# Loading of the second MoE layer's expert weights: issuing engine, split into parts, and pacing

A Trainium2 kernel in raw Bass, reviewed for correctness before it was run.

## The reference

~~~python
import numpy as np
import jax
import jax.numpy as jnp
def _softmax(x, axis=-1):
    return jax.nn.softmax(x, axis=axis)
def _gelu(x):
    return jax.nn.gelu(x, approximate=True)
def _silu(x):
    return jax.nn.silu(x)
def _sigmoid(x):
    return jax.nn.sigmoid(x)
def _layernorm(x, axis=-1, eps=1e-05):
    m = jnp.mean(x, axis=axis, keepdims=True)
    v = jnp.var(x, axis=axis, keepdims=True)
    return (x - m) / jnp.sqrt(v + eps)
def _scatter_add(tgt, idx, src, axis=0):
    return tgt.at[idx].add(src)
def _segment_sum(src, seg, n):
    return jax.ops.segment_sum(src, seg, n)
kernel_name = 'mk_flamingo_gated_d2_seqx_r8_5a418d'
def setup_inputs(seed: int=0):
    np.random.seed(seed)
    _w = jnp.asarray
    def _rec_inputs():
        import jax
        import jax.numpy as jnp
        _rk = jax.random.key(seed)
        x = -0.0002928 + 1 * jax.random.normal(jax.random.fold_in(_rk, 1), (64, 64, 128), jnp.float32)
        _lenS = 64 - jax.random.randint(jax.random.fold_in(_rk, 7), (64,), 0, max(1, 64 // 4) + 1, jnp.int32)
        _lenS2 = 64 - jax.random.randint(jax.random.fold_in(_rk, 8), (64,), 0, max(1, 64 // 4) + 1, jnp.int32)
        _ctx_1024P = jax.random.normal(jax.random.fold_in(_rk, 11), (64, 16, 128), jnp.float32)
        _ctx_1024c = jax.random.dirichlet(jax.random.fold_in(_rk, 511), 0.3 * jnp.ones((16,), jnp.float32), (64, 64))
        _ctx_1024t = jnp.einsum('bsk,bkd->bsd', _ctx_1024c, _ctx_1024P)
        _ctx_1024t = _ctx_1024t * jax.lax.rsqrt(jnp.mean(jnp.square(_ctx_1024t)) + 1e-12) * 0.953939
        ctx_1024 = -1.39393e-06 + 0.999914 * (_ctx_1024t + 0.3 * jax.random.normal(jax.random.fold_in(_rk, 611), (64, 64, 128), jnp.float32))
        _validS = jnp.arange(64)[None, :] < _lenS[:, None]
        _validS2 = jnp.arange(64)[None, :] < _lenS2[:, None]
        _causal = jnp.tril(jnp.ones((64, 64), dtype=bool))
        mask_BxSxS2_ik1 = jnp.where(jnp.broadcast_to(_validS2[:, None, :], (64, 64, 64)), 1, 0).astype(jnp.int32)
        _g = jax.random.normal(jax.random.fold_in(_rk, 9001), (2, 2), jnp.float32)
        _g = jnp.sign(_g) * jnp.maximum(jnp.abs(_g), 1.0) + (_g == 0) * 1.0
        g_xattn = _g[0]
        g_ffn = _g[1]
        return (x, ctx_1024, mask_BxSxS2_ik1, g_xattn, g_ffn)
    x, ctx_1024, mask_BxSxS2_ik1, g_xattn, g_ffn = _rec_inputs()
    def _L0_xattn_setup():
        import jax, jax.numpy as jnp
        import numpy as np
        H = 16
        D_MODEL = 128
        D_K = D_MODEL // H
        key = jax.random.key(seed)
        ks = jax.random.split(key, 12)
        B, S = (2, 256)
        scale = 1.0 / np.sqrt(D_MODEL)
        inp = {'query': jax.random.normal(ks[0], (B, S, D_MODEL), jnp.float32), 'key': jax.random.normal(ks[1], (B, S, D_MODEL), jnp.float32), 'value': jax.random.normal(ks[2], (B, S, D_MODEL), jnp.float32), 'mask': jax.random.randint(ks[3], (B, S, S), 0, 2, jnp.int32), 'w_q': jax.random.normal(ks[4], (D_MODEL, D_MODEL), jnp.float32) * scale, 'b_q': jnp.zeros((D_MODEL,), jnp.float32), 'w_k': jax.random.normal(ks[5], (D_MODEL, D_MODEL), jnp.float32) * scale, 'b_k': jnp.zeros((D_MODEL,), jnp.float32), 'w_v': jax.random.normal(ks[6], (D_MODEL, D_MODEL), jnp.float32) * scale, 'b_v': jnp.zeros((D_MODEL,), jnp.float32), 'w_o': jax.random.normal(ks[7], (D_MODEL, D_MODEL), jnp.float32) * scale, 'b_o': jnp.zeros((D_MODEL,), jnp.float32)}
        return inp
    _L0_xattn_all = _L0_xattn_setup()
    _L0_xattn_in = {k: v for k, v in _L0_xattn_all.items() if k in ('w_q', 'b_q', 'w_k', 'b_k', 'w_v', 'b_v', 'w_o', 'b_o')}
    del _L0_xattn_all
    def _L0_ffn_setup():
        import jax, jax.numpy as jnp
        import numpy as np
        DIM, HIDDEN, E = (128, 512, 8)
        B, L = (2, 256)
        key = jax.random.key(seed)
        ks = jax.random.split(key, 6)
        s_in = 1.0 / np.sqrt(DIM)
        s_h = 1.0 / np.sqrt(HIDDEN)
        return {'x': jax.random.normal(ks[0], (B, L, DIM), dtype=jnp.float32), 'Wg': jax.random.uniform(ks[1], (E, DIM), jnp.float32, -s_in, s_in), 'W1': jax.random.uniform(ks[2], (E, DIM, HIDDEN), jnp.float32, -s_in, s_in), 'b1': jax.random.uniform(ks[3], (E, HIDDEN), jnp.float32, -s_in, s_in), 'W2': jax.random.uniform(ks[4], (E, HIDDEN, DIM), jnp.float32, -s_h, s_h), 'b2': jax.random.uniform(ks[5], (E, DIM), jnp.float32, -s_h, s_h)}
    _L0_ffn_all = _L0_ffn_setup()
    _L0_ffn_in = {k: v for k, v in _L0_ffn_all.items() if k in ('Wg', 'W1', 'b1', 'W2', 'b2')}
    del _L0_ffn_all
    def _L1_xattn_setup():
        import jax, jax.numpy as jnp
        import numpy as np
        B, S, D, H = (2, 256, 128, 16)
        key = jax.random.key(seed)
        ks = jax.random.split(key, 7)
        scale_in = (6.0 / (D + 3 * D)) ** 0.5
        scale_out = (6.0 / (D + D)) ** 0.5
        return {'query': jax.random.normal(ks[0], (B, S, D), jnp.float32), 'key': jax.random.normal(ks[1], (B, S, D), jnp.float32), 'value': jax.random.normal(ks[2], (B, S, D), jnp.float32), 'in_proj_weight': jax.random.uniform(ks[3], (D, 3 * D), jnp.float32, -scale_in, scale_in), 'in_proj_bias': jnp.zeros((3 * D,), jnp.float32), 'out_proj_weight': jax.random.uniform(ks[4], (D, D), jnp.float32, -scale_out, scale_out), 'out_proj_bias': jnp.zeros((D,), jnp.float32), 'num_heads': H}
    _L1_xattn_all = _L1_xattn_setup()
    _L1_xattn_in = {k: v for k, v in _L1_xattn_all.items() if k in ('in_proj_weight', 'in_proj_bias', 'out_proj_weight', 'out_proj_bias')}
    del _L1_xattn_all
    def _L1_ffn_setup():
        import jax, jax.numpy as jnp
        import numpy as np
        E = 16
        K = 2
        LOAD = 1.0
        def _dispatch(xb, pb, cap):
            T, C = xb.shape
            top_k_probs, ei = jax.lax.top_k(pb, K)
            flat = ei.swapaxes(0, 1).ravel()
            one_hot = jax.nn.one_hot(flat, E, dtype=jnp.int32)
            pos = jnp.cumsum(one_hot, axis=0) * one_hot
            pos = pos.reshape(K, T, E).swapaxes(0, 1)
            pos = jnp.max(pos, axis=-1) - 1
            ei2 = flat.reshape(K, T).swapaxes(0, 1)
            xr = jnp.repeat(xb, K, axis=0)
            buf = jnp.zeros((E, cap, C), xb.dtype)
            buf = buf.at[ei2.ravel(), pos.ravel()].set(xr, mode='drop')
            return (top_k_probs, pos, ei2, buf)
        def _collect(eo_b, ei_b, pos_b, tk_b):
            out = eo_b[ei_b, pos_b]
            return jnp.sum(tk_b[..., None] * out, axis=1)
        key = jax.random.key(seed)
        k1, k2, k3, k4, k5 = jax.random.split(key, 5)
        B, T, C, H = (8, 512, 128, 64)
        n_layer = 12
        x = jax.random.normal(k1, (B, T, C), dtype=jnp.float32)
        w_router = jax.random.normal(k2, (C, E), dtype=jnp.float32) * 0.02
        w_fc = jax.random.normal(k3, (E, C, H), dtype=jnp.float32) * 0.02
        w_gate = jax.random.normal(k4, (E, C, H), dtype=jnp.float32) * 0.02
        w_proj = jax.random.normal(k5, (E, H, C), dtype=jnp.float32) * (0.02 * (2 * n_layer) ** (-0.5))
        return {'x': x, 'w_router': w_router, 'w_fc': w_fc, 'w_gate': w_gate, 'w_proj': w_proj}
    _L1_ffn_all = _L1_ffn_setup()
    _L1_ffn_in = {k: v for k, v in _L1_ffn_all.items() if k in ('w_router', 'w_fc', 'w_gate', 'w_proj')}
    del _L1_ffn_all
    return {'x': x, 'ctx_1024': ctx_1024, 'mask_BxSxS2_ik1': mask_BxSxS2_ik1, 'g_xattn': g_xattn, 'g_ffn': g_ffn, 'L0_xattn_w_q': _L0_xattn_in['w_q'], 'L0_xattn_b_q': _L0_xattn_in['b_q'], 'L0_xattn_w_k': _L0_xattn_in['w_k'], 'L0_xattn_b_k': _L0_xattn_in['b_k'], 'L0_xattn_w_v': _L0_xattn_in['w_v'], 'L0_xattn_b_v': _L0_xattn_in['b_v'], 'L0_xattn_w_o': _L0_xattn_in['w_o'], 'L0_xattn_b_o': _L0_xattn_in['b_o'], 'L0_ffn_Wg': _L0_ffn_in['Wg'], 'L0_ffn_W1': _L0_ffn_in['W1'], 'L0_ffn_b1': _L0_ffn_in['b1'], 'L0_ffn_W2': _L0_ffn_in['W2'], 'L0_ffn_b2': _L0_ffn_in['b2'], 'L1_xattn_in_proj_weight': _L1_xattn_in['in_proj_weight'], 'L1_xattn_in_proj_bias': _L1_xattn_in['in_proj_bias'], 'L1_xattn_out_proj_weight': _L1_xattn_in['out_proj_weight'], 'L1_xattn_out_proj_bias': _L1_xattn_in['out_proj_bias'], 'L1_ffn_w_router': _L1_ffn_in['w_router'], 'L1_ffn_w_fc': _L1_ffn_in['w_fc'], 'L1_ffn_w_gate': _L1_ffn_in['w_gate'], 'L1_ffn_w_proj': _L1_ffn_in['w_proj']}
def reference(x, ctx_1024, mask_BxSxS2_ik1, g_xattn, g_ffn, L0_xattn_w_q, L0_xattn_b_q, L0_xattn_w_k, L0_xattn_b_k, L0_xattn_w_v, L0_xattn_b_v, L0_xattn_w_o, L0_xattn_b_o, L0_ffn_Wg, L0_ffn_W1, L0_ffn_b1, L0_ffn_W2, L0_ffn_b2, L1_xattn_in_proj_weight, L1_xattn_in_proj_bias, L1_xattn_out_proj_weight, L1_xattn_out_proj_bias, L1_ffn_w_router, L1_ffn_w_fc, L1_ffn_w_gate, L1_ffn_w_proj):
    import jax
    import jax.numpy as jnp
    def _L0_xattn_ref(query, key, value, mask, w_q, b_q, w_k, b_k, w_v, b_v, w_o, b_o):
        import jax, jax.numpy as jnp
        import numpy as np
        H = 16
        D_MODEL = 128
        D_K = D_MODEL // H
        B, S, _ = query.shape
        q = query @ w_q.T + b_q
        k = key @ w_k.T + b_k
        v = value @ w_v.T + b_v
        q = q.reshape(B, S, H, D_K).transpose(0, 2, 1, 3)
        k = k.reshape(B, S, H, D_K).transpose(0, 2, 1, 3)
        v = v.reshape(B, S, H, D_K).transpose(0, 2, 1, 3)
        scores = jnp.einsum('bhqd,bhkd->bhqk', q, k)
        m = mask[:, None, :, :]
        scores = jnp.where(m == 0, jnp.float32(-1000000000.0), scores)
        scores = scores / jnp.sqrt(jnp.float32(D_K))
        attn = jax.nn.softmax(scores, axis=-1)
        ctx = jnp.einsum('bhqk,bhkd->bhqd', attn, v)
        ctx = ctx.transpose(0, 2, 1, 3).reshape(B, S, H * D_K)
        return ctx @ w_o.T + b_o
    def _L0_ffn_ref(x, Wg, W1, b1, W2, b2):
        import jax, jax.numpy as jnp
        import numpy as np
        DIM, HIDDEN, E = (128, 512, 8)
        B, L = (2, 256)
        gate_logits = jnp.einsum('bld,ed->ble', x, Wg)
        top1 = jnp.argmax(gate_logits, axis=-1)
        out = jnp.zeros_like(x)
        for e in range(E):
            mask = (top1 == e)[..., None]
            h = jax.nn.gelu(jnp.einsum('bld,dh->blh', x, W1[e]) + b1[e], approximate=False)
            y = jnp.einsum('blh,hd->bld', h, W2[e]) + b2[e]
            out = jnp.where(mask, y, out)
        return out
    def _L1_xattn_ref(query, key, value, in_proj_weight, in_proj_bias, out_proj_weight, out_proj_bias, num_heads):
        import jax, jax.numpy as jnp
        import numpy as np
        B, S, D, H = (2, 256, 128, 16)
        qbs, qss, qds = query.shape
        b, s, d = value.shape
        qw, kw, vw = jnp.split(in_proj_weight, 3, axis=-1)
        qb, kb, vb = jnp.split(in_proj_bias, 3, axis=-1)
        q = (query @ qw + qb).reshape(qbs, qss, num_heads, -1)
        k = (key @ kw + kb).reshape(b, s, num_heads, -1)
        v = (value @ vw + vb).reshape(b, s, num_heads, -1)
        scale = q.shape[-1] ** (-0.5)
        scores = jnp.einsum('bqhd,bkhd->bhqk', q * scale, k)
        attn = jax.nn.softmax(scores, axis=-1)
        out = jnp.einsum('bhqk,bkhd->bqhd', attn, v)
        return out.reshape(qbs, qss, qds) @ out_proj_weight + out_proj_bias
    def _L1_ffn_ref(x, w_router, w_fc, w_gate, w_proj):
        import jax, jax.numpy as jnp
        import numpy as np
        E = 16
        K = 2
        LOAD = 1.0
        def _dispatch(xb, pb, cap):
            T, C = xb.shape
            top_k_probs, ei = jax.lax.top_k(pb, K)
            flat = ei.swapaxes(0, 1).ravel()
            one_hot = jax.nn.one_hot(flat, E, dtype=jnp.int32)
            pos = jnp.cumsum(one_hot, axis=0) * one_hot
            pos = pos.reshape(K, T, E).swapaxes(0, 1)
            pos = jnp.max(pos, axis=-1) - 1
            ei2 = flat.reshape(K, T).swapaxes(0, 1)
            xr = jnp.repeat(xb, K, axis=0)
            buf = jnp.zeros((E, cap, C), xb.dtype)
            buf = buf.at[ei2.ravel(), pos.ravel()].set(xr, mode='drop')
            return (top_k_probs, pos, ei2, buf)
        def _collect(eo_b, ei_b, pos_b, tk_b):
            out = eo_b[ei_b, pos_b]
            return jnp.sum(tk_b[..., None] * out, axis=1)
        B, T, C = x.shape
        cap = int(LOAD * K * max(1, T / E))
        g = jnp.einsum('btc,ce->bte', x, w_router)
        gate_probs = jax.nn.softmax(g, axis=-1)
        top_k_probs, positions, indices, expert_inputs = jax.vmap(lambda xb, pb: _dispatch(xb, pb, cap))(x, gate_probs)
        expert_inputs = jnp.swapaxes(expert_inputs, 0, 1).reshape(E, B * cap, C)
        gg = jnp.einsum('enc,ech->enh', expert_inputs, w_gate)
        h = jnp.einsum('enc,ech->enh', expert_inputs, w_fc)
        h = jax.nn.silu(gg) * h
        o = jnp.einsum('enh,ehc->enc', h, w_proj)
        expert_outputs = jnp.swapaxes(o.reshape(E, B, cap, C), 0, 1)
        y = jax.vmap(_collect)(expert_outputs, indices, positions, top_k_probs)
        return y
    x = x + jnp.tanh(g_xattn[0]) * _L0_xattn_ref(_layernorm(x, axis=-1), ctx_1024, ctx_1024, mask_BxSxS2_ik1, L0_xattn_w_q, L0_xattn_b_q, L0_xattn_w_k, L0_xattn_b_k, L0_xattn_w_v, L0_xattn_b_v, L0_xattn_w_o, L0_xattn_b_o)
    x = x + jnp.tanh(g_ffn[0]) * _L0_ffn_ref(_layernorm(x, axis=-1), L0_ffn_Wg, L0_ffn_W1, L0_ffn_b1, L0_ffn_W2, L0_ffn_b2)
    x = x + jnp.tanh(g_xattn[1]) * _L1_xattn_ref(_layernorm(x, axis=-1), ctx_1024, ctx_1024, L1_xattn_in_proj_weight, L1_xattn_in_proj_bias, L1_xattn_out_proj_weight, L1_xattn_out_proj_bias, 16)
    x = x + jnp.tanh(g_ffn[1]) * _L1_ffn_ref(_layernorm(x, axis=-1), L1_ffn_w_router, L1_ffn_w_fc, L1_ffn_w_gate, L1_ffn_w_proj)
    return x
_drawn_inputs = setup_inputs
def setup_inputs(seed=0):
    import zlib
    import numpy as np
    out = dict(_drawn_inputs(seed))
    spreads = {'g_ffn': (-1.0, 0.6),
     'L0_xattn_b_q': (0.0, 0.291),
     'L0_xattn_b_k': (0.0, 0.8),
     'L0_xattn_b_v': (0.0, 0.1),
     'L0_xattn_b_o': (0.0, 0.1),
     'L1_xattn_in_proj_bias': (0.0, 0.1),
     'L1_xattn_out_proj_bias': (0.0, 0.1)}
    factors = {'L0_ffn_b1': 4.673,
     'L0_ffn_b2': 3.334,
     'L1_ffn_w_router': 8.0,
     'L1_ffn_w_fc': 8.0,
     'L1_ffn_w_gate': 8.0,
     'L1_ffn_w_proj': 8.0}
    for name, (base, spread) in spreads.items():
        noise = np.random.default_rng([zlib.crc32(name.encode()), seed]).standard_normal(out[name].shape)
        drawn = base * np.exp(spread * noise) if base else spread * noise
        out[name] = jnp.asarray(drawn.astype(out[name].dtype))
    for name, factor in factors.items():
        out[name] = (out[name] * factor).astype(out[name].dtype)
    return out
~~~

## The kernel before

This version passed the check below.

Parts that the change does not touch are left out, as marked.

~~~python
from contextlib import ExitStack
import concourse.bass as bass
from concourse import mybir
F32 = mybir.dt.float32
BF16 = mybir.dt.bfloat16
I32 = mybir.dt.int32
U32 = mybir.dt.uint32
ALU = mybir.AluOpType
ACT = mybir.ActivationFunctionType
X = mybir.AxisListType.X
B, S, D = 64, 64, 128
H, DK = 16, 8
HP = H // 2
VW = 2 + 2 * DK
P = 128
NT = B * S // P
E0, HID0 = 8, 512
NC0 = HID0 // P
REGION = B * S + P
MAX_TILES = NT + E0 - 1
FULL_GROUPS = 6
FULL_FROM = 20
FULL_TILES = -(-(FULL_FROM * P - E0 * (P - 1)) // P)
SIZES = (2, 2, 4, 4, 4, 4, 4, 4, 2, 2)
ROWS = E0 * REGION + (MAX_TILES - NT) * P
PADS = E0 + MAX_TILES - NT
RW = D + 1
E1, HID1 = 16, 64
CAP = 2 * S // E1
SLOTS = E1 * CAP
EPS = 1e-5
SCALE = DK ** -0.5
MASKED = -2.0 ** 100
# ... lines 34 to 41 left out
        assert self.k <= self.n
        ins.then_inc(self.sem, 1)
        self.eng.wait_ge(self.sem, self.base + self.k)
Q = 4
NG = len(SIZES)
class Unit:
    def __init__(self, i, first, n, k):
        self.i, self.first, self.n, self.k, self.last = i, first, n, k, first + n - 1
        self.tiles = range(first, first + n)
class Group:
    def __init__(self, i, first, n, unit):
        self.i, self.first, self.n, self.last = i, first, n, first + n - 1
        self.own, self.local = i % NG, first % NT
        self.tiles = range(first, first + n)
        self.units = [Unit(unit + k, first + 2 * k, min(2, n - 2 * k), k) for k in range((n + 1) // 2)]
        for u in self.units:
            u.group = self
    def at(self, ring):
        return self.i % ring
GROUPS = []
for _ in range(2):
    for n in SIZES:
        GROUPS.append(Group(len(GROUPS), GROUPS[-1].last + 1 if GROUPS else 0, n, GROUPS[-1].units[-1].i + 1 if GROUPS else 0))
FULL_AT = 28
REST_AT = 39
SLOTS_AT = (31.5, 32, 33, 34, 35, 36, 37, 38, 39, 39.6, 40, 40.5, 41)
FULL_SLOTS = len(SLOTS_AT)
def slot_at(n):
    return SLOTS_AT[n]
MOVES_AT = 2 * NT - 1
EXPERTS_AT = MOVES_AT + NT // 8
RAISE_AT = EXPERTS_AT + 5
SINGLY = 7
ONE_BY_ONE = GROUPS[SINGLY].first
ALL_RAISED = ONE_BY_ONE + SINGLY + 2
assert GROUPS[FULL_GROUPS - 1].last + 1 == FULL_FROM
GROUP_OF_UNIT = {u.i: g.i for g in GROUPS for u in g.units}
GROUP_OF = {t: g for g in GROUPS for t in g.tiles}
def tiles_to(i):
    return GROUPS[i].last + 1 if i >= 0 else 0
def units_to(i):
    return GROUPS[i].units[-1].i + 1 if i >= 0 else 0
def head(skew):
    return lambda g: g.first + skew
def tail(skew):
    return lambda g: g.last + skew
def shift(skew):
    return lambda t: t + skew
def unit_head(skew):
    return lambda u: u.group.first + skew + u.k
def unit_tail(skew):
    return lambda u: u.group.last + skew + u.k
def unit_end(skew):
    return lambda u: u.last + skew
LAST_GROUPS = 5
def lag(g):
    return 1 if g.own > LAST_GROUPS else len(g.units)
def settled(skew, steady, short, later=()):
    return lambda g: g.last + (steady if g.own < short else lag(g) + skew + (g.own in later))
def run(steps):
    at = [(when(item), n, step, item) for n, (step, items, when) in enumerate(steps) for item in items]
    for _, _, step, item in sorted(at, key=lambda entry: entry[:2]):
        step(item)
class Programs:
    def __init__(self):
        self.sync = self.gpsimd = self.scalar = self.vector = self.tensor = None
class Bank:
    def __init__(self, eng):
# ... lines 110 to 114 left out
def attention(nc, ctx, space, x_all, r_xn, ws, dram, rs, hooks):
    R = 4
    CR = 3
    XR = 3
    NR = 4
    HQ = H // 4
    QUARTER = P // 4
    sb = space.take
    def ps(name, shape, dt=F32):
        return ctx.enter_context(nc.psum_tensor(name, shape, dt))
    def sem(name):
        return nc.alloc_semaphore(name=name)
# ... lines 127 to 140 left out
    logits = sb("l_logits", [P, 2, Q, E0])
    rank_now = sb("rank_now", [P, 2 * Q * E1])
    probT = sb("probT", [P, 2, HP, P])
    rden = sb("rden", [P, 2 * HP, 2])
# ... lines 145 to 162 left out
    both = sb("both", [P, 2, Q, E1], BF16)
    ranks_of = sb("ranks_of", [P, 2, Q, E1])
    rank_at = sb("rank_at", [P, 2, Q])
    base = sb("base", [P, 2, Q])
    over = sb("over", [P, 2, Q])
    low = sb("low", [P, NT])
    raised = sb("raised", [P, 2, E1])
    raised_last = sb("raised_last", [P, NT - ONE_BY_ONE, E1])
    S_ps = [ps("S_ps0", [P, 2, 512]), ps("S_ps1", [P, 2, 512])]
    T_ps = ps("T_ps", [P, Q, P])
    A_ps = ps("A_ps", [P, 512])
    X_ps = ps("X_ps", [P, Q, P])
    Q_ps = ps("Q_ps", [P, Q, P])
    L_ps = [bank[:, :, :].rearrange("p u c -> p (u c)") for bank in (X_ps, Q_ps)]
    V_ps = Q_ps[:, :, :].rearrange("p u (b j d) -> p u b j d", b=2, j=HP)
    AV = A_ps[:, 0:2 * HP * VW].rearrange("p (m c) -> p m c", c=VW)
# ... lines 179 to 198 left out
    kblk_ready = sem("kblk_ready")
    scored = sem("scored")
    max_ready = sem("max_ready")
    shifted = sem("shifted")
# ... lines 203 to 205 left out
    rden_ready = sem("rden_ready")
    divided = sem("divided")
    av_turned = sem("av_turned")
    avT_ready = sem("avT_ready")
    y_made = sem("y_made")
    y_added = sem("y_added")
    r_stats_ready = sem("r_stats_ready")
    r_ready = sem("r_ready")
    r_xn_ready = sem("r_xn_ready")
    r_turned = sem("r_turned")
    r_xnT_ready = sem("r_xnT_ready")
    logits_made = sem("logits_made")
    logits_read = sem("logits_read")
    ranks_read = sem("ranks_read")
    choose_chain = sem("choose_chain")
    chosen_ready = sem("chosen_ready")
    ranked = sem("ranked")
    rows_chain = sem("rows_chain")
    counted = sem("counted")
    rows_ready = sem("rows_ready")
    scattered = [[sem(f"scattered{part}{k}") for k in range(4)] for part in ("_full", "_rest")]
    top_ready = sem("top_ready")
    top_known = sem("top_known")
    gap_ready = sem("gap_ready")
    assign_chain = sem("assign_chain")
    both_ready = sem("both_ready")
    slot_chain = sem("slot_chain")
    slots_known = sem("slots_known")
    raised_done = sem("raised_done")
    lowered = sem("lowered")
    summed = sem("summed")
    x_banks = {}
    done = {"row_written": rows_ready, "scattered": scattered, "kept": kept, "slots_known": slots_known, "raised_done": raised_done, "summed": summed,
            "shifted": shifted, "probT_ready": probT_ready, "y_added": y_added, "r_xn_ready": r_xn_ready,
            "divided": divided, "Y_ps": A_ps, "X_ps": X_ps, "counted": counted, "x_bank": x_banks}
    def of(layer):
        w, r, hook = ws[layer], rs[layer], hooks[layer]
        masked = layer == 0
        E = E0 if masked else E1
        short = 3 if masked else LAST_GROUPS
        later = (3, 4, 6) if masked else ()
        groups = GROUPS[layer * NG:(layer + 1) * NG]
        units = [u for g in groups for u in g.units]
        tiles = range(layer * NT, (layer + 1) * NT)
        early = [] if masked else groups[:3]
        late = [g for g in groups if g not in early]
        early_units = [u for g in early for u in g.units]
        late_units = [u for u in units if u not in early_units]
        main, ahead = Programs(), Programs()
        def x_of(t):
            return x_all[:, t % NT * D:(t % NT + 1) * D]
        def x_pair(u):
            return x_all[:, u.first % NT * D:(u.first % NT + 2) * D].rearrange("p (u d) -> p d u", u=2)
        def pair_of(of_group, u):
            return of_group[:, 2 * u.k:2 * u.k + 2, :].rearrange("p u c -> p (u c)")
        def x_group(g):
            return x_all[:, g.local * D:(g.local + g.n) * D].rearrange("p (u d) -> p u d", u=g.n)
        def dram_rows(g):
            return slice(g.local * P, (g.local + g.n) * P)
        def routed(g):
            return 1 if g.own in (6, 7, 9) else 0
        def logits_of(g):
            return L_ps[routed(g)][:, 0:g.n * E].rearrange("p (u e) -> p u e", e=E)
        def ranks(g):
            return L_ps[routed(g)][:, 0:(g.n + 1) * E0].rearrange("p (u e) -> p u e", e=E0)
        def ranks_kept(g):
            return rank_now[:, 0:(g.n + 1) * E0].rearrange("p (u e) -> p u e", e=E0)
        def slot_ranks(g):
            return L_ps[routed(g)][:, 0:2 * g.n * E1].rearrange("p (k u e) -> p k u e", k=2, e=E1)
        def slot_ranks_kept(g):
            return rank_now[:, 0:2 * g.n * E1].rearrange("p (k u e) -> p k u e", k=2, e=E1)
        def half_of(h):
            return S_ps[h][:, :, 0:HQ * S].rearrange("p r (e k) -> p r e k", k=S)
# ... lines 279 to 303 left out
        def sync_ahead(sp):
            return [(sync_steps(sp)[1], early, lambda g: NT - 4 + 2 * g.own)]
        def sync(sp):
            load_x, load_ctx, load_mask, keep = sync_steps(sp)
            steps = [(load_x, groups, head(-13)), (load_ctx, late, head(-12))]
            if masked:
                steps += [(load_mask, groups, head(-11)), (keep, groups, tail(5))]
            run(steps + hook["sync"](sp))
        main.sync, ahead.sync = sync, sync_ahead
        def gpsimd_steps(pool):
            def blocks(t):
                g = GROUP_OF[t]
                pool.wait_ge(kT_ready, g.i + 1)
                wait(pool, scored, t - 1)
                nc.gpsimd.tensor_tensor(
                    k_blk[:, t % 2, :, :, :],
# ... lines 320 to 384 left out
        def scalar(act):
# ... lines 386 to 392 left out
            def xnT_out(g):
                act.wait_ge(x_turned, g.i + 1)
                wait(act, q_made, g.i)
                nc.scalar.copy(xnT[:, 0:g.n, :], X_ps[:, 0:g.n, :]).then_inc(xnT_ready, 1)
            def q_out(g):
                act.wait_ge(q_made, g.i + 1)
                wait(act, scored, tiles_to(g.i - R))
                nc.scalar.activation(qT[:, g.at(R), 0:g.n, :], Q_ps[:, 0:g.n, :], ACT.Identity, bias=w["bq"][:, 0:1]).then_inc(qT_ready, 1)
            def exp(h):
# ... lines 402 to 406 left out
            def avT_out(g):
                act.wait_ge(av_turned, g.i + 1)
                wait(act, y_made, g.i)
                nc.scalar.copy(avT[:, 0:g.n, :], X_ps[:, 0:g.n, :]).then_inc(avT_ready, 1)
            def r_normed(u):
                g = u.group
# ... lines 413 to 417 left out
            def r_xnT_out(g):
                act.wait_ge(r_turned, g.i + 1)
                wait(act, logits_made, g.i - 1)
                nc.scalar.copy(r_xnT[:, g.i % 2, 0:g.n, :], (X_ps, Q_ps)[routed(g)][:, 0:g.n, :]).then_inc(r_xnT_ready, 1)
            def keep_logits(g):
                act.wait_ge(logits_made, g.i + 1)
# ... lines 424 to 460 left out
        def vector(dve):
            def maximum(h):
                def step(t):
                    dve.wait_ge(scored, t + 1)
                    nc.vector.tensor_reduce(maxes[:, t % 2, h, :, :], half_of(h), X, ALU.max).then_inc(max_ready, 1)
                return step
# ... lines 467 to 475 left out
            def divide(u):
# ... lines 477 to 481 left out
                nc.vector.tensor_tensor(av[:, at:at + u.n, :].rearrange("p u (j r d) -> p (u j) r d", j=HP, r=2),
                                        AV[:, 0:m, 2:].rearrange("p m (r d) -> p m r d", r=2),
                                        rden[:, 0:m, :].unsqueeze(3).to_broadcast([P, m, 2, DK]),
                                        ALU.mult).then_inc(divided, 1)
            def add(g):
                dve.wait_ge(y_made, g.i + 1)
                dve.wait_ge(bo_added, g.i + 1)
                nc.vector.tensor_tensor(x_group(g), X_ps[:, 0:g.n, :], x_group(g), ALU.add).then_inc(y_added, 1)
            def stat(u):
                g = u.group
# ... lines 492 to 507 left out
            def mask(g):
                n, at = g.n, g.at(R)
                dve.wait_ge(mask_loaded[at], 16 * (g.i // R + 1))
                wait(dve, scored, tiles_to(g.i - R))
                nc.vector.tensor_scalar(mask_bias[:, at, 0:n, :], mask_in[:, at, 0:n, :], 0.0, MASKED, ALU.is_equal, ALU.mult).then_inc(mask_made, 1)
            def choose(g):
# ... lines 514 to 526 left out
            def rows(g):
# ... lines 528 to 530 left out
                step(nc.vector.tensor_tensor(place[:, 0:n, :], ranks_kept(g)[:, 0:n, :], w["start"][:, :].unsqueeze(1).to_broadcast([P, n, E0]), ALU.add))
                nc.vector.tensor_tensor(w["start"][:, :], w["start"][:, :], ranks_kept(g)[:, n, :], ALU.add).then_inc(counted, 1)
                step(nc.vector.tensor_tensor(picked[:, 0:n, :], place[:, 0:n, :], chosen[:, g.i % 2, 0:n, :], ALU.mult))
                step(nc.vector.tensor_reduce(row_all[:, at], picked[:, 0:n, :], X, ALU.add))
# ... lines 535 to 555 left out
            def lower_last(_):
                at = slice(ONE_BY_ONE, NT)
                dve.wait_ge(top_ready, NT)
                nc.vector.tensor_tensor(raised_last[:, :, :], r["logits"][:, at, :],
                                        r["top"][:, at, 0:1].to_broadcast([P, NT - ONE_BY_ONE, E1]), ALU.subtract).then_inc(lowered, 1)
            def sum_last(_):
                dve.wait_ge(raised_done, ALL_RAISED)
# ... lines 563 to 612 left out
        def tensor(pe):
# ... lines 614 to 664 left out
            def score(t):
# ... lines 666 to 678 left out
                for b in range(2):
                    for q in range(4):
                        rows = slice(q * 32, (q + 1) * 32)
                        last = nc.tensor.matmul(S_ps[q // 2][b * S:(b + 1) * S, q % 2, 0:HQ * S], qT[rows, g.at(R), u, b * S:(b + 1) * S],
                                                k_blk[rows, t % 2, b, :, :], start=not masked, stop=True,
                                                skip_group_check=True, tile_position=(q * 32, b * S))
                last.then_inc(scored, 1)
            def turn_probs(h):
                def step(t):
# ... lines 688 to 694 left out
            def attend(t):
# ... lines 696 to 698 left out
                pe.wait_ge(v_ready, u.i + 1)
                wait(pe, divided, u.i)
                pe.wait_ge(probT_ready, 2 * t + 2)
                part = S if masked else QUARTER
# ... lines 703 to 709 left out
            def turn_av(g):
                pe.wait_ge(divided, units_to(g.i))
                x_bank.take(avT_ready, g.i + 1)
                for u in g.units:
# ... lines 714 to 732 left out
def experts0(nc, ctx, space, r, done):
    RINGS = 16
    DEEP = 4
    def sb(name, shape, dt=F32):
        return space.take("f0_" + name, shape, dt)
    def ps(name, shape, dt=F32):
        return ctx.enter_context(nc.psum_tensor("f0_" + name, shape, dt))
    def sem(name):
        return nc.alloc_semaphore(name="f0_" + name)
# ... lines 742 to 808 left out
    def tile_vector(dve):
        def bias(t):
            need_table(dve, t)
            e = dve.value_load(entry(1, t), min_val=0, max_val=E0 - 1)
            if t == 0:
                dve.wait_ge(done["kept"][0], 16 * FULL_GROUPS)
            dve.wait_ge(hidden, t + 1)
            wait(dve, y_ready, t - 1)
# ... lines 817 to 829 left out
    def drain_vector(dve):
# ... lines 831 to 845 left out
        def count_full(_):
            dve.wait_ge(r["casts"], 7)
            dve.wait_ge(done["counted"], FULL_GROUPS)
            vec.tensor_tensor(over[:, :, :], start[:, :].unsqueeze(2).to_broadcast([P, E0, NT]), r["full"][:, :, :], ALU.is_ge).then_inc(full_chain, 1)
            dve.wait_ge(full_chain, 1)
# ... lines 851 to 865 left out
        def list_rest(_):
            dve.wait_ge(done["counted"], NG)
            dve.wait_ge(taken_chain, 5)
            vec.tensor_copy(pad_at[:, :], start[0:1, :]).then_inc(pads_known, 1)
# ... lines 870 to 917 left out
    def drain_sync(sp):
        return [(load(sp), range(FULL_TILES), lambda t: FULL_AT + 2.5), (pad_ends(sp, range(0, E0, 2)), once, lambda _: REST_AT)]
    def sync(sp):
        step = load(sp)
        for t in range(FULL_TILES, MAX_TILES):
            step(t)
        all_sent(sp)
    def tile_gpsimd(pool):
        def send(t):
            if t == 0:
                pool.wait_ge(done["kept"][0], 16 * FULL_GROUPS)
            if t == FULL_TILES:
                pool.wait_ge(done["kept"][1], 16 * (NG - FULL_GROUPS))
            pool.wait_ge(y_out, t + 1)
            pool.wait_ge(rows_in[t % RINGS], 16 * (t // RINGS + 1))
# ... lines 933 to 955 left out
    def drain_scalar(eng):
        def warm(_):
            eng.wait_ge(done["probT_ready"], 2 * NT)
            act.activation(warmed[:, :], r["eps"][:, 0:1], ACT.Gelu)
        sooner, later = tile_scalar(eng)
# ... lines 961 to 964 left out
    def tile_tensor(eng):
        def turn(t):
            if t == 0:
                eng.wait_ge(done["shifted"], 2 * NT)
            eng.wait_ge(rows_in[t % RINGS], 16 * (t // RINGS + 1))
            wait(eng, turned_out, t - 1)
# ... lines 971 to 979 left out
        def down(t):
            if t == 0:
                eng.wait_ge(table, 1)
                eng.wait_ge(done["probT_ready"], 2 * NT)
                eng.wait_ge(done["divided"], units_to(NG - 1))
            need_table(eng, t)
            e = eng.value_load(entry(1, t), min_val=0, max_val=E0 - 1)
# ... lines 987 to 1007 left out
def moe1(nc, ctx, space, late, r, x_all, r_xn, tg, out, done):
    PARTS = 2
    K = NT // PARTS
    NB = B // PARTS
    N = NB * CAP
    PAIRS = E1 // 2
    TURNS = K // PAIRS
    OUTS = 4
    RING = 8
    def sem(name):
        return nc.alloc_semaphore(name="m1_" + name)
    def ps(name, shape, dt=F32):
        return ctx.enter_context(nc.psum_tensor("m1_" + name, shape, dt))
# ... lines 1021 to 1058 left out
    def known(eng, t):
        eng.wait_ge(done["slots_known"], GROUP_OF[NT + t].own + 1)
    def buffer(t):
        return t % 2 if t < K else 0
# ... lines 1063 to 1084 left out
    def vector(dve):
# ... lines 1086 to 1092 left out
        def weighted():
            dve.wait_ge(done["raised_done"], ALL_RAISED)
            dve.wait_ge(done["summed"], 1)
            vec.reciprocal(prob[:, :], total[:, :]).then_inc(probs_known, 1)
            dve.wait_ge(probs_known, 1)
# ... lines 1098 to 1116 left out
    def gpsimd(eng):
        def back(t):
            eng.wait_ge(done["raised_done"], ALL_RAISED)
            wait(eng, weights, t - 1)
            pool.tensor_scalar(other[:, t % 2, :], iota, slot[:, 1, t:t + 1], gap[:, t:t + 1], ALU.is_equal, ALU.mult).then_inc(other_ready, 1)
        second_half(skip, back)
    def move_scalar(eng):
        def move(t):
            eng.wait_ge(moved, t + 1)
            act.copy(slotsT[:, :, 2 * t:2 * t + 2, :].rearrange("p e b s -> p b e s"),
                     X_ps[buffer(t)][:, :, 0:SLOTS].rearrange("p b (e s) -> p b e s", e=E1)).then_inc(moved_out, 1)
        return move
    def gated_scalar(eng):
# ... lines 1130 to 1137 left out
            act.activation(silu[:, n % 2, :], H_ps[n % 2][:, 0, 0:N], ACT.Silu).then_inc(silu_done, 1)
        def gated(n):
            silu_of(n)
            if n > 0:
                out_of(n - 1)
            if n == PARTS * PAIRS - 1:
                out_of(n)
        return silu_of, out_of, gated
    def scalar(eng):
        def back(t):
            eng.wait_ge(turned, t + 1)
            wait(eng, y_ready, t - 1)
            act.copy(turned_now[:, t % 2, :], T_ps[t % 2][:, :]).then_inc(turned_out, 1)
        second_half(gated_scalar(eng)[2], back)
    def move_tensor(eng):
        def move(t):
            if t < 2:
                eng.wait_ge(done["shifted"], 4 * NT)
            eng.wait_ge(done["r_xn_ready"], NT + t + 1)
            eng.wait_ge(matrix, t + 1)
            wait(eng, moved_out, t - 1 if t < K else t)
            for b in range(2):
                rows = slice(b * S, (b + 1) * S)
                last = pe.matmul(X_ps[buffer(t)][:, b, 0:SLOTS], r_xn[rows, t, 0:D], dispatch[rows, t % RING, :],
                                 start=True, stop=True, skip_group_check=True)
            last.then_inc(moved, 1)
        return move
    def experts_tensor(eng):
        def up(n):
            c, q = n // PAIRS, n % PAIRS
            if q == 0:
                eng.wait_ge(moved_out, (c + 1) * K)
            if n == 0:
                eng.wait_ge(weights_in, 16 * 3)
                eng.wait_ge(done["probT_ready"], 4 * NT)
                eng.wait_ge(done["divided"], units_to(2 * NG - 1))
            wait(eng, hid_ready, n - 1)
            for g, w in enumerate((gate, fc)):
                for half in range(2):
                    last = pe.matmul(H_ps[n % 2][half * HID1:(half + 1) * HID1, g, 0:N], w[:, 2 * q + half, :],
                                     slotsT[:, 2 * q + half, c * NB:(c + 1) * NB, :].rearrange("p b s -> p (b s)"), start=True, stop=True,
                                     skip_group_check=True)
            last.then_inc(up_done, 1)
        def down(n):
            q = n % PAIRS
            eng.wait_ge(hid_ready, n + 1)
            wait(eng, out_done, 2 * n)
            for half in range(2):
                rows = slice(half * HID1, (half + 1) * HID1)
                last = pe.matmul(O_ps[half], proj[rows, q, :], hid[rows, n % 2, :], start=True, stop=True, skip_group_check=True)
            last.then_inc(down_done, 1)
        def experts(n):
            up(n)
            if n > 0:
                down(n - 1)
            if n == PARTS * PAIRS - 1:
                down(n)
        return up, down, experts
    def tensor(eng):
        def weigh(t):
            eng.wait_ge(turned_out, t + 1)
            wait(eng, y_out, t - 1)
            for b in range(2):
                last = pe.matmul(Y_ps[t % 2][b * S:(b + 1) * S, :], turned_now[:, t % 2, 2 * P + b * S:2 * P + (b + 1) * S],
                                 turned_now[:, t % 2, b * P:(b + 1) * P], start=True, stop=True, skip_group_check=True)
            last.then_inc(y_ready, 1)
        def back(t):
            c = t // K
            if t % K == 0:
                eng.wait_ge(out_done, 2 * PAIRS * (c + 1))
                eng.wait_ge(moved_out, NT)
                eng.wait_ge(done["slots_known"], NG)
            eng.wait_ge(weights, t + 1)
            wait(eng, turned_out, t - 1)
# ... lines 1212 to 1217 left out
        weigh(NT - 1)
    def sync(sp):
        for t in range(NT):
            sp.wait_ge(y_out, t + 1)
            sp.dma_start(out[t * P:(t + 1) * P, :], final[:, t % OUTS, :]).then_inc(stored[t % OUTS], 16)
        for s in stored:
            sp.wait_ge(s, 16 * NT // OUTS)
    stage.sync, stage.gpsimd, stage.scalar, stage.vector, stage.tensor = sync, gpsimd, scalar, vector, tensor
    return stage, (move_gpsimd, move_scalar, move_vector, move_tensor), (gated_scalar, gated_vector, experts_tensor)
IN_A = [("ident", P), ("wq", D), ("wk", D), ("bq", 1), ("bk", 1), ("bv", 1), ("head_rows", H // 4), ("tile_at", 1), ("row_at", 1)]
IN_B = [("wv", D), ("wo", D), ("before0", P), ("before1", P), ("ones1", P), ("router0", E0), ("router1", E1)]
IN_1 = [("wq", D), ("wk", D), ("bq", 1), ("bk", 1), ("bv", 1), ("wv", D), ("wo", D)]
IN_ROWS = [("gates", 4), ("bo0", D), ("bo1", D), ("iota", SLOTS), ("from_last", E1),
           ("start", E0), ("region", E0), ("edges", NT), ("upto", E0 * E0)]
def width(parts):
    return sum(n for _, n in parts)
def cut(whole, parts):
    out, at = {}, 0
    for name, n in parts:
        out[name] = whole[:, at:at + n]
        at += n
# ... lines 1239 to 1249 left out
def program(nc, d, out):
    with ExitStack() as ctx:
        space = Space(nc, (nc.sbuf_base + 31) // 32 * 32)
        sb = space.take
        def sem(name):
            return nc.alloc_semaphore(name=name)
# ... lines 1256 to 1275 left out
        shared = {"sorted": nc.dram_tensor("sorted_rows", (ROWS, RW), F32, kind="Internal").ap(),
                  "x_mid": nc.dram_tensor("x_mid", (B * S + PADS * P, D), F32, kind="Internal").ap(),
# ... lines 1278 to 1302 left out
        for name, shape in (("w1", [P, E0, HID0]), ("w2", [P, E0, NC0, D]), ("b1", [P, E0, NC0]), ("b2", [P, E0, D])):
            f0[name] = sb("f0_" + name, shape)
        experts, parts = experts0(nc, banks[1], space, r0, done)
        banks[1].close()
        assert space.at <= nc.sbuf_usable_end, (space.at, nc.sbuf_usable_end)
        second, moves, halves = moe1(nc, banks[2], freed, late, r1, x_all, r_xn, tg, out, done)
        assert freed.at <= nc.sbuf_usable_end and late.at <= freed.at
        banks[2].close()
        def pieces(act):
            parts = [(f0["b1"][:, :, :], d["b1"]), (f0["b2"][:, :, :], d["b2"].partition_broadcast(P))]
            for e in range(E0):
                parts.append((f0["w2"][:, e, :, :], d["W2"][e].rearrange("(c p) d -> p c d", p=P)))
            for e in range(E0):
                parts.append((f0["w1"][:, e, :], d["W1"][e]))
            def ask(k):
                nc.scalar.dma_start(*parts[k]).then_inc(f0["in"], 16)
            return ask, range(len(parts))
        def scale_out(k):
            what = f0["w2"][:, k, :, :] if k < E0 else f0["b2"][:, 4 * (k - E0):4 * (k - E0) + 4, :]
# ... lines 1322 to 1336 left out
        def product(_):
            nc.tensor.wait_ge(in_b, 16)
            for n, w in enumerate((w0, w1)):
                nc.tensor.wait_ge(bv_laid, n + 1)
                nc.tensor.matmul(Y_ps[:, n * D:(n + 1) * D], bv_rows[:, n, :], w["wo"][:, :], start=True, stop=True).then_inc(bv_wo, 1)
        def fold(_):
            vec = nc.vector
            vec.wait_ge(tanh_done, 1)
            vec.wait_ge(bv_wo, 2)
            for n, w in enumerate((w0, w1)):
                vec.tensor_tensor(w["bo"][:, :], w["bo"][:, :], Y_ps[:, n * D:(n + 1) * D], ALU.add).then_inc(bo_scaled, 1)
                vec.tensor_scalar(w["wo"][:, :], w["wo"][:, :], tg[:, n:n + 1], None, ALU.mult).then_inc(bo_scaled, 1)
            for n, w in enumerate((w0, w1)):
                vec.wait_ge(bo_scaled, 3 * n + 2)
                vec.tensor_scalar(w["bo"][:, :], w["bo"][:, :], tg[:, n:n + 1], None, ALU.mult).then_inc(bo_scaled, 1)
            vec.wait_ge(bo_scaled, 6)
            vec.sem_inc(r0["bias_ready"], 1)
        def cast(_):
            vec = nc.vector
            for name in ("before0", "before1", "ones1"):
                vec.tensor_copy(bf[name + "_bf"][:, :], w0[name][:, :]).then_inc(r0["casts"], 1)
            vec.memset(bf["ones0_bf"][:, :], 1.0).then_inc(r0["casts"], 1)
            vec.wait_ge(in_rows, 16)
            vec.tensor_tensor(r0["reach"][:, :, :], w0["region"][:, :].unsqueeze(2).to_broadcast([P, E0, NT]),
                              w0["edges"][:, :].unsqueeze(1).to_broadcast([P, E0, NT]), ALU.add).then_inc(r0["casts"], 1)
            vec.wait_ge(r0["casts"], 6)
            vec.tensor_scalar(r0["full"][:, :, :], r0["reach"][:, :, :], float(P), None, ALU.add).then_inc(r0["casts"], 1)
        def pad(_):
            vec = nc.vector
            vec.wait_ge(in_ids, 16)
            vec.memset(r0["pads"][:, :, :], 0.0).then_inc(r0["ids_ready"], 1)
            vec.tensor_copy(r_xn[:, :, D:RW].rearrange("p n c -> p (n c)").bitcast(I32), ids[:, 0:NT]).then_inc(r0["ids_ready"], 1)
            vec.wait_ge(r0["ids_ready"], 1)
            vec.tensor_copy(r0["pads"][:, :, D:RW].rearrange("p n c -> p (n c)").bitcast(I32), ids[:, NT:]).then_inc(r0["pads_ready"], 1)
        def pad_out(sp):
            def step(_):
                sp.wait_ge(r0["pads_ready"], 1)
                sp.dma_start(r0["sorted"][E0 * REGION:ROWS, :].rearrange("(n p) d -> p n d", p=P), r0["pads"][:, E0:, :]).then_inc(r0["padded"], 16)
            return step
        def ask_ids(sp):
            return lambda _: sp.dma_start(ids[:, :], d["ids"]).then_inc(in_ids, 16)
        def ask_f1(_):
            nc.scalar.dma_start(f1["gate"][:, :, :], d["w_gate"].rearrange("e d h -> d e h")).then_inc(f1["in"], 16)
            nc.scalar.dma_start(f1["fc"][:, :, :], d["w_fc"].rearrange("e d h -> d e h")).then_inc(f1["in"], 16)
            nc.scalar.dma_start(f1["proj"][:, :, :], d["w_proj"].rearrange("(a two) h d -> (two h) a d", two=2)).then_inc(f1["in"], 16)
        once = [0]
        hooks[0].update(
            sync=lambda sp: [(ask_ids(sp), once, lambda _: -8), (pad_out(sp), once, lambda _: 6)] + ahead.sync(sp) + parts["sync"](sp),
            gpsimd=lambda pool: parts["gpsimd"](pool),
            scalar=lambda act: [(gates, once, lambda _: -8), (pieces(act)[0], pieces(act)[1], lambda k: 2 + k),
                                (scale_out, range(E0 + 2), lambda k: 21 + k)] + parts["scalar"](act),
            vector=lambda dve: [(lay_bv, once, lambda _: -11), (fold, once, lambda _: -5), (cast, once, lambda _: 2), (pad, once, lambda _: 4)] + parts["vector"](dve),
            tensor=lambda pe: [(product, once, lambda _: -6)] + parts["tensor"](pe))
        half = NT // 2
        def move_at(t):
            return MOVES_AT + t // 4 if t < half else EXPERTS_AT + (t - half) // 2
        def matrix_at(t):
            return MOVES_AT - 7 + t if t < 8 else move_at(t) - 1
        def dispatch_at(t):
            return matrix_at(t) + (t < 8)
        def expert_at(n):
            return EXPERTS_AT + n
        sooner = [t for t in range(NT) if (t % 4 < 2 if t < half else t % 2 == 0)]
        later = [t for t in range(NT) if t not in sooner]
        pairs = range(E1 // 2)
        hooks[1].update(
            first_scalar=lambda act: [(moves[1](act), sooner, move_at)],
            first_tensor=lambda pe: [(moves[3](pe), sooner, move_at)],
            sync=lambda sp: [],
            gpsimd=lambda pool: [(moves[0](pool), range(NT), matrix_at)],
            scalar=lambda act: [(ask_f1, once, lambda _: NT + 4), (halves[0](act)[0], pairs, expert_at), (moves[1](act), later, move_at),
                                (halves[0](act)[1], pairs[:-1], lambda n: expert_at(n) + 1)],
            vector=lambda dve: [(moves[2](dve), range(NT), dispatch_at), (halves[1](dve), pairs, expert_at)],
            tensor=lambda pe: [(halves[2](pe)[0], pairs, expert_at), (moves[3](pe), later, move_at),
                               (halves[2](pe)[1], pairs[:-1], lambda n: expert_at(n) + 1)])
        hooks[0].update(first_scalar=lambda act: [], first_tensor=lambda pe: [])
        first, _ = of(0)
        then, ahead = of(1)
        block = ctx.enter_context(nc.Block())
        @block.sync
        def _(sp):
            first.sync(sp)
            experts.sync(sp)
            then.sync(sp)
            second.sync(sp)
        @block.gpsimd
        def _(pool):
            nc.gpsimd.memset(w0["eps"][:, :], EPS).then_inc(consts, 1)
            nc.gpsimd.memset(w0["minus_half"][:, :], -0.5).then_inc(consts, 1)
            pool.wait_ge(consts, 2)
            first.gpsimd(pool)
            experts.gpsimd(pool)
            ahead.gpsimd(pool)
            then.gpsimd(pool)
            second.gpsimd(pool)
        @block.scalar
        def _(act):
            act.dma_start(col_a[:, :], d["col_a"]).then_inc(in_a, 16)
            act.dma_start(col_b[:, :], d["col_b"]).then_inc(in_b, 16)
            act.dma_start(row_constants[:, :], d["rows"].partition_broadcast(P)).then_inc(in_rows, 16)
            act.dma_start(col_1[:, :], d["col_1"]).then_inc(in_1, 16)
            first.scalar(act)
            experts.scalar(act)
            run(ahead.scalar(act))
# ... lines 1441 to 1455 left out
def kernel(**inputs):
# ... lines 1457 to 1462 left out
    T = B * S
    arrays = {
        "x": i["x"].reshape(T, D), "ctxT": i["ctx_1024"].reshape(T, D).T, "mask": i["mask_BxSxS2_ik1"].reshape(T, S),
    }
    parts = [{}, {}, {"gates": np.concatenate([i["g_xattn"].ravel(), i["g_ffn"].ravel()])}]
    for n, (q, k, v, o) in enumerate((
            (i["L0_xattn_w_q"].T, i["L0_xattn_w_k"].T, i["L0_xattn_w_v"].T, i["L0_xattn_w_o"].T),
            tuple(i["L1_xattn_in_proj_weight"][:, m * D:(m + 1) * D] for m in range(3)) + (i["L1_xattn_out_proj_weight"],))):
        parts[n].update(wq=q, wk=k, wv=v, wo=o)
    bias = i["L1_xattn_in_proj_bias"]
    parts[0].update(bq=i["L0_xattn_b_q"], bk=i["L0_xattn_b_k"], bv=i["L0_xattn_b_v"])
    parts[1].update(bq=bias[:D], bk=bias[D:2 * D], bv=bias[2 * D:])
    parts[2].update(bo0=i["L0_xattn_b_o"], bo1=i["L1_xattn_out_proj_bias"])
    columns, rows = parts[0], parts[2]
    p = np.arange(P)
    columns["ident"] = np.eye(P, dtype=np.float32)
# ... lines 1479 to 1502 left out
    d = {k: nc.dram_tensor(f"in_{k}", a.shape, my.dt.from_np(a.dtype), kind="ExternalInput").ap() for k, a in arrays.items()}
    out = nc.dram_tensor("out_0", (T, D), my.dt.from_np(np.dtype("float32")), kind="ExternalOutput").ap()
# ... lines 1505 to 1508 left out
~~~

## The change

The three large loads of `gate`, `fc` and `proj` for the second MoE layer leave the ScalarE queue, where all were issued together at step `NT + 4`. They become twelve smaller loads, four experts at a time, issued from the sync engine. Each waits on the `scored` count, so the transfers are spread over the last third of layer 1's attention, after the x and context loads have been issued. The first expert matmul then waits for all twelve completions.

~~~diff
--- before.py
+++ after.py
@@ -71,8 +71,10 @@
 MOVES_AT = 2 * NT - 1
 EXPERTS_AT = MOVES_AT + NT // 8
 RAISE_AT = EXPERTS_AT + 5
 SINGLY = 7
+F1_PARTS = 4
+F1_FROM = NT + 19
 ONE_BY_ONE = GROUPS[SINGLY].first
 ALL_RAISED = ONE_BY_ONE + SINGLY + 2
 assert GROUPS[FULL_GROUPS - 1].last + 1 == FULL_FROM
 GROUP_OF_UNIT = {u.i: g.i for g in GROUPS for u in g.units}
@@ -236,9 +238,9 @@
     summed = sem("summed")
     x_banks = {}
     done = {"row_written": rows_ready, "scattered": scattered, "kept": kept, "slots_known": slots_known, "raised_done": raised_done, "summed": summed,
             "shifted": shifted, "probT_ready": probT_ready, "y_added": y_added, "r_xn_ready": r_xn_ready,
-            "divided": divided, "Y_ps": A_ps, "X_ps": X_ps, "counted": counted, "x_bank": x_banks}
+            "divided": divided, "Y_ps": A_ps, "X_ps": X_ps, "counted": counted, "x_bank": x_banks, "scored": scored}
     def of(layer):
         w, r, hook = ws[layer], rs[layer], hooks[layer]
         masked = layer == 0
         E = E0 if masked else E1
@@ -1167,9 +1169,9 @@
             c, q = n // PAIRS, n % PAIRS
             if q == 0:
                 eng.wait_ge(moved_out, (c + 1) * K)
             if n == 0:
-                eng.wait_ge(weights_in, 16 * 3)
+                eng.wait_ge(weights_in, 16 * 3 * F1_PARTS)
                 eng.wait_ge(done["probT_ready"], 4 * NT)
                 eng.wait_ge(done["divided"], units_to(2 * NG - 1))
             wait(eng, hid_ready, n - 1)
             for g, w in enumerate((gate, fc)):
@@ -1374,12 +1376,20 @@
                 sp.dma_start(r0["sorted"][E0 * REGION:ROWS, :].rearrange("(n p) d -> p n d", p=P), r0["pads"][:, E0:, :]).then_inc(r0["padded"], 16)
             return step
         def ask_ids(sp):
             return lambda _: sp.dma_start(ids[:, :], d["ids"]).then_inc(in_ids, 16)
-        def ask_f1(_):
-            nc.scalar.dma_start(f1["gate"][:, :, :], d["w_gate"].rearrange("e d h -> d e h")).then_inc(f1["in"], 16)
-            nc.scalar.dma_start(f1["fc"][:, :, :], d["w_fc"].rearrange("e d h -> d e h")).then_inc(f1["in"], 16)
-            nc.scalar.dma_start(f1["proj"][:, :, :], d["w_proj"].rearrange("(a two) h d -> (two h) a d", two=2)).then_inc(f1["in"], 16)
+        def ask_f1(sp):
+            parts = []
+            for k in range(F1_PARTS):
+                e = slice(k * E1 // F1_PARTS, (k + 1) * E1 // F1_PARTS)
+                a = slice(e.start // 2, e.stop // 2)
+                parts += [(f1["gate"][:, e, :], d["w_gate"][e].rearrange("e d h -> d e h")),
+                          (f1["fc"][:, e, :], d["w_fc"][e].rearrange("e d h -> d e h")),
+                          (f1["proj"][:, a, :], d["w_proj"][e].rearrange("(a two) h d -> (two h) a d", two=2))]
+            def ask(k):
+                sp.wait_ge(done["scored"], F1_FROM + k - 1)
+                sp.dma_start(*parts[k]).then_inc(f1["in"], 16)
+            return ask, range(len(parts)), lambda k: F1_FROM + k
         once = [0]
         hooks[0].update(
             sync=lambda sp: [(ask_ids(sp), once, lambda _: -8), (pad_out(sp), once, lambda _: 6)] + ahead.sync(sp) + parts["sync"](sp),
             gpsimd=lambda pool: parts["gpsimd"](pool),
@@ -1401,11 +1411,11 @@
         pairs = range(E1 // 2)
         hooks[1].update(
             first_scalar=lambda act: [(moves[1](act), sooner, move_at)],
             first_tensor=lambda pe: [(moves[3](pe), sooner, move_at)],
-            sync=lambda sp: [],
+            sync=lambda sp: [ask_f1(sp)],
             gpsimd=lambda pool: [(moves[0](pool), range(NT), matrix_at)],
-            scalar=lambda act: [(ask_f1, once, lambda _: NT + 4), (halves[0](act)[0], pairs, expert_at), (moves[1](act), later, move_at),
+            scalar=lambda act: [(halves[0](act)[0], pairs, expert_at), (moves[1](act), later, move_at),
                                 (halves[0](act)[1], pairs[:-1], lambda n: expert_at(n) + 1)],
             vector=lambda dve: [(moves[2](dve), range(NT), dispatch_at), (halves[1](dve), pairs, expert_at)],
             tensor=lambda pe: [(halves[2](pe)[0], pairs, expert_at), (moves[3](pe), later, move_at),
                                (halves[2](pe)[1], pairs[:-1], lambda n: expert_at(n) + 1)])
~~~

## The check

The check is the build for the chip, then a run in the instruction-level simulator with its race detector on. The run must end, and the outputs must be finite and agree with the reference within bounds. The ways it can end:

A. it passes
B. a data race: two accesses to the same memory (SBUF, PSUM or DRAM) that nothing orders, a PSUM bank conflict among them
C. a semaphore race: a wait that different increments can meet, or an increment or clear that is not ordered with a wait and can change what the wait sees
D. deadlock or hang: instructions wait on each other for ever, whether the build finds the cycle, the simulator stops, or the run times out
E. NaN or inf turns up in an output or on the way
F. wrong values: finite, but they differ from the reference by more than the check allows
G. a read of memory that was never written or still holds another tile's data, or an access out of bounds
H. the build refuses the kernel: no space, an operand or instruction that the hardware rules do not allow, or a check of the builder such as low-precision accumulation
I. the chip stops the program with an error

## The review, before the run

**Semaphore totals.** `ask_f1` builds three transfers for each `k` in `range(F1_PARTS)`, 12 in all, each with `.then_inc(f1["in"], 16)`, for a total of 192. The consumer now waits `eng.wait_ge(weights_in, 16 * 3 * F1_PARTS)`, also 192. That is the full sum, so several loads in flight on one semaphore cannot meet it early. `down` reads `proj` with no wait of its own, but it follows `up(0)` on PE. No other wait on `weights_in` is visible. A second one at 48 in a left-out line would be wrong, but the old readers shown are all on PE.

**Pacing waits.** `NT` is 32, so `F1_FROM` is 51. The waits are `scored >= F1_FROM + k - 1`, which is 50 to 61 for k = 0..11. `scored` rises once per tile (`last.then_inc(scored, 1)`) over 64 tiles in both layers and is raised only by PE in order. Every value is reachable, and no other increment can meet the waits.

**Deadlock on the sync queue.** A wait on `scored` would be dangerous if a load needed for those scores stood behind it. The last group of layer 1 starts at tile 62. `load_x` at `head(-13)` therefore ends at step 49, and `load_ctx` at `head(-12)` ends at step 50. The f1 steps sit at 51 to 62, so every load that scoring needs is already issued. `keep` and `load_mask` belong to layer 0 only. `second.sync` comes after and needs only `y_out`.

**Deadlock on PE.** `up(0)` sits at `EXPERTS_AT` = 63 + 4 = 67 and needs sync to have passed `scored >= 61`. `move(0)`, at step 63, already waits `done["shifted"] >= 4 * NT`, which needs every tile scored. The earlier version ran, so all scores precede step 63 in PE order, and the new cycle cannot close.

**Reuse of the SBUF under f1.** This place deserves the least trust, because the allocation lines are left out. The weights probably lie over layer 0's expert buffers. The old loads were issued on ScalarE at step 36, behind the waits that ScalarE had passed by then. The new loads start only after tile 49 is scored. So the new ordering includes everything the old one had. Sync has also passed `all_sent(sp)` in `experts.sync`. Loading later cannot meet a new user of that memory, since the old load already owned it from step 36.

**Scored handle.** `"scored": scored` is added to the same `done` dictionary that `experts0` and `moe1` receive. `ask_f1` looks it up only while the sync program is emitted, after `attention` has built it.

**Slices and layouts.** `e` is `slice(4k, 4k+4)` and `a` is `slice(2k, 2k+2)`. Gate and fc move `[128, 4, 64]` on both sides. For proj the source `(4, 64, 128)` becomes `(two h) a d` = `[128, 2, 128]`, with `two` stepping 8192 = 64 × 128, so the merge is regular. Destination `[:, a, :]` matches. The four parts cover 16 experts and 8 pairs without gap or overlap, so no unwritten weight is read.

**Python scoping.** The local `parts` in `ask_f1` shadows the outer one only inside that function. It returns a `(step, items, when)` tuple, which `run` expects, and `[ask_f1(sp)]` is a list as before.

**ScalarE schedule.** Removing the `ask_f1` entry shifts the later entries' indices uniformly. The sort key `(when, n)` keeps their relative order.

**DMA rules.** These are plain fp32 copies with contiguous last dimensions of 256 or 512 bytes and 128 partitions outermost. The Trainium skill's page "DMA: Bandwidth & Descriptors" assigns simple loads to sync, and the descriptor counts are far below its limit.

**Numerics.** The arithmetic and values are unchanged.

Chances: A 0.92, B 0.03, C 0.01, D 0.015, E 0.002, F 0.008, G 0.005, H 0.008, I 0.002.

Forecast: A.

## The result

The version passed the check. It also gave the right result on a Trainium2 chip.

## Which parts matter

Each of these was run through the same check:

- the change without its part at lines 1171 to 1171 (from `eng.wait_ge(weights_in, 16 * 3)`) of the kernel before: failed with a semaphore race ("SemaphoreRace: PE (I-14654) waits for semaphore $116 f1_weights_in >= 48, which can be met by SP (I-938) (incremented it to 16), SP (I-940) (incremented it to 32), SP (I-942) (incremented it to 48) and also by SP (I-956) (incremented it to 160), SP (I-958) (incremented it to 176), SP (I-960) (incremented it to 192): on hardware the wait may pass after either.")

## Why

**The completion count decides.** `ask_f1` appends three pairs in each of `F1_PARTS` = 4 passes, so sync issues 12 loads. Each carries `.then_inc(f1["in"], 16)`, for a total of 192. The consumer in `up` waits `eng.wait_ge(weights_in, 16 * 3 * F1_PARTS)`, also 192, which only all 12 completions together can reach.

The run with the old wait left in shows what a slip here does. The check refused it: PE "waits for semaphore $116 f1_weights_in >= 48, which can be met by SP (I-938) (incremented it to 16), SP (I-940) (incremented it to 32), SP (I-942) (incremented it to 48) and also by SP (I-956) (incremented it to 160)" and two later ones. With up to 12 loads in flight, 48 stands for no particular three of them. The first expert matmul could then start while weights it needs are still on their way. The Trainium skill, in "DMA: Bandwidth & Descriptors", says the completions of one issuing engine need not come in issue order.

**The pacing waits can all be met.** `sp.wait_ge(done["scored"], F1_FROM + k - 1)` with `F1_FROM` = 51 and k = 0..11 asks for 50 to 61. `last.then_inc(scored, 1)` runs once per tile on PE, 64 times over both layers. A start of 55 would make the last wait 65, a value never reached (not run).

**The sync queue does not block its own producer.** The last group of layer 1 starts at tile 62. Its x load is placed at step 49 by `head(-13)` and its context load at step 50 by `head(-12)`. The first weight load is at step 51. Every x and context load of layer 1 therefore stands before the first new wait in sync's code. Had the same loads waited for a tile whose x or context load stood behind them, sync and PE would have waited on each other (not run).

**PE does not block the loads either.** The last wait needs 61 scored tiles. `up(0)` is placed at step 67. Before it on PE stands `move(0)` at step 63, with `eng.wait_ge(done["shifted"], 4 * NT)`, and the kernel before ran to its end with that wait, so all scores precede `up(0)` in PE's code.

**The pieces tile the tensors.** `e` covers experts 4k to 4k+3 and `a` covers pairs 2k and 2k+1. Source and destination are `[128, 4, 64]` for `gate` and `fc`, and `[128, 2, 128]` for `proj`. Over four passes every expert and pair is written once. A wrong bound on `a` could have left part of `proj` unwritten or written twice (not run).

**Memory under the weights.** Sync finishes `experts.sync(sp)`, which ends in `all_sent(sp)`, before `then.sync(sp)`. It also waits for tile 49's scores, which PE computes after the layer-0 expert matmuls if its block, which is left out, has the order of the printed ones. That orders the loads behind layer 0's expert work on those two engines. They no longer stand in ScalarE's queue behind the waits that it had passed, and the lines that would order them behind ScalarE's readers are left out. The race detector reported nothing.

**Not settled.** The allocation lines that decide what lies under `f1` are left out, so which earlier buffers it covers is not shown. No run changed the pacing or the issuing engine separately, so whether the `scored` waits are needed for correctness or only for pacing is open. Whether the change saves time is not shown either.

## On a chip

This version also gave the right result on a Trainium2 chip, which is the only evidence shown about this version on silicon. The simulator pass leaves open the real completion order of the 12 transfers, which the skill's DMA page says is not FIFO per issuing engine; the wait for the full 192 makes that order irrelevant. Nothing shown tells how the paced loads affect time.

## The review in hindsight

The review was right, and the deciding step was "The consumer now waits `eng.wait_ge(weights_in, 16 * 3 * F1_PARTS)`, also 192. That is the full sum, so several loads in flight on one semaphore cannot meet it early." The run with the old wait of 48 confirms that this line carries the change. The review also said that a second wait at 48 in a left-out line would be wrong; it did not name the failure such a wait gives, which is a semaphore race. Placing the loads at steps 49 and 50 against the new waits from step 51 on closed the deadlock question on the sync queue with numbers.

One real weakness: "after the exps that free the score banks, which come later than step 36 on ScalarE" is stated as fact, although the lines that place those steps are not printed, and the score banks `S_ps` are read by VectorE's `maximum` and `subtract`, not by the exps. The printed support is narrower: `all_sent(sp)` on sync, and the wait for tile 49's scores; PE's own block is left out too. The review did mark this place as deserving the least trust.

## What to carry to other kernels

When one load is split into several on the same semaphore, recount the increments and raise every wait that needs all of them to the full total. A wait left at the old total can be met by different subsets of the loads in flight, which the check here reported as a semaphore race. When a wait is added to a queue, also check that its value can be reached and that every load of that queue which its producer needs to reach the value stands before it.
